# Start-up scheduling on TensorE and VectorE: filler matmuls in two waiting spells, and the second unit's down projection spread over more steps of the first body

A Trainium2 kernel in raw Bass, reviewed for correctness before it was run.

## The reference

~~~python
import numpy as np
import jax
import jax.numpy as jnp
def _softmax(x, axis=-1):
    return jax.nn.softmax(x, axis=axis)
def _gelu(x):
    return jax.nn.gelu(x, approximate=True)
def _silu(x):
    return jax.nn.silu(x)
def _sigmoid(x):
    return jax.nn.sigmoid(x)
def _layernorm(x, axis=-1, eps=1e-05):
    m = jnp.mean(x, axis=axis, keepdims=True)
    v = jnp.var(x, axis=axis, keepdims=True)
    return (x - m) / jnp.sqrt(v + eps)
def _scatter_add(tgt, idx, src, axis=0):
    return tgt.at[idx].add(src)
def _segment_sum(src, seg, n):
    return jax.ops.segment_sum(src, seg, n)
kernel_name = 'mk_recurrent_d1_jaxref_r8_2fecbe'
def setup_inputs(seed: int=0):
    np.random.seed(seed)
    _w = jnp.asarray
    def _L0_attn_setup():
        import jax, jax.numpy as jnp
        import numpy as np
        D = 128
        H = 16
        HD = D // H
        EPS = 1e-06
        def rms_norm(x, w):
            xf = x.astype(jnp.float32)
            rms = jnp.sqrt(jnp.mean(xf * xf, axis=-1, keepdims=True) + EPS)
            return (xf / rms * w.astype(jnp.float32)).astype(x.dtype)
        key = jax.random.key(seed)
        ks = jax.random.split(key, 6)
        B, S = (2, 256)
        x = jax.random.normal(ks[0], (B, S, D), dtype=jnp.float32)
        Wqkv = jax.random.normal(ks[1], (3 * D, D), dtype=jnp.float32) * (1.0 / np.sqrt(D))
        bqkv = jax.random.normal(ks[2], (3 * D,), dtype=jnp.float32) * 0.02
        Wproj = jax.random.normal(ks[3], (D, D), dtype=jnp.float32) * (1.0 / np.sqrt(D))
        bproj = jax.random.normal(ks[4], (D,), dtype=jnp.float32) * 0.02
        qn_w = jnp.ones((HD,), dtype=jnp.float32)
        kn_w = jnp.ones((HD,), dtype=jnp.float32)
        return {'x': x, 'Wqkv': Wqkv, 'bqkv': bqkv, 'Wproj': Wproj, 'bproj': bproj, 'qn_w': qn_w, 'kn_w': kn_w}
    _L0_attn_in = _L0_attn_setup()
    def _L0_ffn_setup():
        import jax, jax.numpy as jnp
        import numpy as np
        DIM = 128
        HIDDEN = 384
        SCALE = 1.0 / 127.0
        def _dequant(w_int, dtype):
            return w_int.astype(dtype) * jnp.asarray(SCALE, dtype)
        key = jax.random.key(seed)
        k_x, k_g, k_u, k_d = jax.random.split(key, 4)
        x = jax.random.normal(k_x, (4, 256, DIM), dtype=jnp.float32)
        w_gate = jax.random.randint(k_g, (HIDDEN, DIM), -127, 128, dtype=jnp.int32)
        w_up = jax.random.randint(k_u, (HIDDEN, DIM), -127, 128, dtype=jnp.int32)
        w_down = jax.random.randint(k_d, (DIM, HIDDEN), -127, 128, dtype=jnp.int32)
        return {'x': x, 'w_gate': w_gate, 'w_up': w_up, 'w_down': w_down}
    _L0_ffn_in = _L0_ffn_setup()
    _d = {'L0_attn_x': _L0_attn_in['x'], 'L0_attn_Wqkv': _L0_attn_in['Wqkv'], 'L0_attn_bqkv': _L0_attn_in['bqkv'], 'L0_attn_Wproj': _L0_attn_in['Wproj'], 'L0_attn_bproj': _L0_attn_in['bproj'], 'L0_attn_qn_w': _L0_attn_in['qn_w'], 'L0_attn_kn_w': _L0_attn_in['kn_w'], 'L0_ffn_w_gate': _L0_ffn_in['w_gate'], 'L0_ffn_w_up': _L0_ffn_in['w_up'], 'L0_ffn_w_down': _L0_ffn_in['w_down']}
    _x0 = _d['L0_attn_x']
    _d['L0_attn_x'] = jax.random.normal(jax.random.fold_in(jax.random.key(seed), 1), (4, 1024, 128), dtype=_x0.dtype)
    del _x0
    return _d
def reference(L0_attn_x, L0_attn_Wqkv, L0_attn_bqkv, L0_attn_Wproj, L0_attn_bproj, L0_attn_qn_w, L0_attn_kn_w, L0_ffn_w_gate, L0_ffn_w_up, L0_ffn_w_down):
    def _L0_attn_ref(x, Wqkv, bqkv, Wproj, bproj, qn_w, kn_w):
        import jax, jax.numpy as jnp
        import numpy as np
        D = 128
        H = 16
        HD = D // H
        EPS = 1e-06
        def rms_norm(x, w):
            xf = x.astype(jnp.float32)
            rms = jnp.sqrt(jnp.mean(xf * xf, axis=-1, keepdims=True) + EPS)
            return (xf / rms * w.astype(jnp.float32)).astype(x.dtype)
        B, S, _ = x.shape
        qkv = x @ Wqkv.T + bqkv
        qkv = qkv.reshape(B, S, 3, H, HD)
        q, k, v = (qkv[:, :, 0], qkv[:, :, 1], qkv[:, :, 2])
        q = rms_norm(q, qn_w)
        k = rms_norm(k, kn_w)
        q = q.transpose(0, 2, 1, 3)
        k = k.transpose(0, 2, 1, 3)
        v = v.transpose(0, 2, 1, 3)
        scale = 1.0 / np.sqrt(HD)
        scores = jnp.einsum('bhsd,bhtd->bhst', q, k) * scale
        attn = jax.nn.softmax(scores, axis=-1)
        out = jnp.einsum('bhst,bhtd->bhsd', attn, v)
        out = out.transpose(0, 2, 1, 3).reshape(B, S, D)
        return out @ Wproj.T + bproj
    def _L0_ffn_ref(x, w_gate, w_up, w_down):
        import jax, jax.numpy as jnp
        import numpy as np
        DIM = 128
        HIDDEN = 384
        SCALE = 1.0 / 127.0
        def _dequant(w_int, dtype):
            return w_int.astype(dtype) * jnp.asarray(SCALE, dtype)
        wg = _dequant(w_gate, x.dtype)
        wu = _dequant(w_up, x.dtype)
        wd = _dequant(w_down, x.dtype)
        gate = jnp.einsum('bsd,hd->bsh', x, wg)
        up = jnp.einsum('bsd,hd->bsh', x, wu)
        h = jax.nn.silu(gate) * up
        return jnp.einsum('bsh,dh->bsd', h, wd)
    x = L0_attn_x
    xn = _layernorm(x, axis=-1)
    s = _L0_attn_ref(xn, L0_attn_Wqkv, L0_attn_bqkv, L0_attn_Wproj, L0_attn_bproj, L0_attn_qn_w, L0_attn_kn_w)
    g = _silu(_L0_ffn_ref(xn, L0_ffn_w_gate, L0_ffn_w_up, L0_ffn_w_down))
    x = x + s * g
    return x
_drawn_inputs = setup_inputs
def setup_inputs(seed=0):
    import zlib
    import numpy as np
    out = dict(_drawn_inputs(seed))
    spreads = {'L0_attn_qn_w': (1.0, 0.2), 'L0_attn_kn_w': (1.0, 0.2)}
    factors = {}
    for name, (base, spread) in spreads.items():
        noise = np.random.default_rng([zlib.crc32(name.encode()), seed]).standard_normal(out[name].shape)
        drawn = base * np.exp(spread * noise) if base else spread * noise
        out[name] = jnp.asarray(drawn.astype(out[name].dtype))
    for name, factor in factors.items():
        out[name] = (out[name] * factor).astype(out[name].dtype)
    return out
~~~

## The kernel before

This version passed the check below.

Parts that the change does not touch are left out, as marked.

~~~python
from contextlib import ExitStack
import concourse.bass as bass
from concourse import mybir
F32 = mybir.dt.float32
BF16 = mybir.dt.bfloat16
I32 = mybir.dt.int32
U32 = mybir.dt.uint32
ALU = mybir.AluOpType
ACT = mybir.ActivationFunctionType
AX_X = mybir.AxisListType.X
AX_XY = mybir.AxisListType.XY
P = 128
D = 128
H = 16
HD = D // H
HIDDEN = 384
HC = HIDDEN // P
B, S = 4, 1024
UNIT = 512
T = UNIT // P
UNITS = B * S // UNIT
QUADS = H // 4
KT = S // P
STEPS = QUADS * KT
GROUPS = 2 * STEPS
PARTS = 3
ROWS = PARTS * PARTS * HD
KROWS = ROWS + PARTS
SRING = 3
PRING = 8
VW = 32
BLOCKS = UNIT // VW
LN_EPS = 1e-5
RMS_EPS = 1e-6
W_SCALE = 1.0 / 127.0
SCORE_SCALE = HD ** -0.5
SAFE_BOUND = 60.0
RSQRT_MAGIC = 1597463007.0
POST_JOBS = [(2, "proj", 0)]
PREP_JOBS = [(7, "qkv", 0), (8, "qkv", 1), (9, "qkv", 2), (10, "qkv", 3)]
FFN_JOBS = [(4, "gate", 0), (5, "gate", 1), (6, "gate", 2), (12, "up", 0), (14, "up", 1), (16, "up", 2),
            (26, "down", 0)]
DOWN_STEPS = {20: 0, 22: 1, 24: 2, 26: 3}
X_T_STEP, K_T_STEP, K_SPLIT_STEP, Q_T_STEP, Q_SPLIT_STEP = 1, 17, 19, 21, 25
GENERAL_JOBS = [(0, "xT", 0)] + [(1 + t, "qkv", t) for t in range(T)] + [(5, "kT", 1), (6, "qT", 0)]
FIRST_JOBS = [(0, "xT", 0)] + [(1 + t, "qkv", t) for t in range(T)] + [(5, "qT", 0), (6, "kT", 1), (7, "down", 0), (8, "down", 1)]
SECOND_JOBS = GENERAL_JOBS
TANH_GATE_GROUP = 16
TANH_Y_GROUP = 60
LATE_TANH_GROUP = 8
LATE_G2_STEP = 6
X_STATS_STEPS = (26, 28, 29)
RMS_STEPS = {11: (0, 1), 12: (2,), 13: (3, 4)}
class Jobs:
    def __init__(self, jobs, before):
        self.order = [(name, arg) for _, name, arg in sorted(jobs)]
        self.steps = [step for step, _, _ in sorted(jobs)]
        self.before = before
    def free(self, name, arg=0):
        return self.before + self.order.index((name, arg))
    def filled(self, name, arg=0):
        return self.before + self.order.index((name, arg)) + 1
    def at(self, step):
        return [job for job, s in zip(self.order, self.steps) if s == step]
def jobs_of(post, prep, before):
    return Jobs(POST_JOBS * post + (PREP_JOBS + FFN_JOBS) * prep, before)
N_GENERAL, N_POST, N_FIRST = len(GENERAL_JOBS), len(POST_JOBS), len(FIRST_JOBS)
N_NEXT = len(PREP_JOBS) + len(FFN_JOBS)
LAST_JOBS = Jobs(POST_JOBS, N_FIRST + (UNITS - 2) * N_NEXT + (UNITS - 1) * N_POST)
def slot_of(g):
    return 1 if g == GROUPS - 1 else g % SRING
def last_user(g):
    slot = slot_of(g)
    return next(k for k in range(g - 1, g - 6, -1) if slot_of(k % GROUPS) == slot)
def attention_ffn(nc, x, WqkvT, bqkv, WprojT, bproj, qn_w, kn_w, w_gateT, w_upT, w_downT, out, force_general=False):
    with ExitStack() as ctx:
        def sb(name, shape, dt=F32):
            return ctx.enter_context(nc.sbuf_tensor(name, shape, dt))
        def sem(name):
            return ctx.enter_context(nc.semaphore(name))
        q_rows = nc.dram_tensor("q_rows", (UNITS, H, HD, PARTS, UNIT), BF16, kind="Internal").ap()
        k_rows = nc.dram_tensor("k_rows", (B, PARTS, HD, H, S), BF16, kind="Internal").ap()
        shifts = nc.dram_tensor("shifts", (UNITS, PARTS, H, UNIT), BF16, kind="Internal").ap()
        scores = ctx.enter_context(nc.psum_tensor("scores", [P, SRING, 2, 512], F32))
        heads_o = ctx.enter_context(nc.psum_tensor("heads_o", [P, UNIT], F32))
        misc = ctx.enter_context(nc.psum_tensor("misc", [P, 512], F32))
        x_all = sb("x_all", [P, UNITS * T, D])
        g2_all = sb("g2_all", [P, UNITS * T, D])
        v_all = sb("v_all", [P, UNITS * T, D])
        k_ring = sb("k_ring", [KROWS, QUADS, 4, S], BF16)
        q_ring = sb("q_ring", [KROWS, QUADS, 4, UNIT], BF16)
        v_ring = sb("v_ring", [P, QUADS, KT, 4, VW])
        probs = sb("probs", [P, PRING, 2, UNIT])
        ident = sb("ident", [P, P])
        wqkv = sb("wqkv", [P, 3 * D])
        bqkv_b = sb("bqkv_b", [P, 3 * D])
        wproj = sb("wproj", [P, D])
        bproj_b = sb("bproj_b", [P, D])
        norm_w = sb("norm_w", [P, 2])
        norm_rows = sb("norm_rows", [1, 2, HD])
        bound = sb("bound", [1, HD + 2])
        unsafe = sb("unsafe", [1, 1], I32)
        w_ffn = sb("w_ffn", [P, 3, HIDDEN])
        early = probs[:].rearrange("p a b c -> p (a b c)")
        w_int = early[:, 0:3 * HIDDEN].bitcast(I32).rearrange("p (w h) -> p w h", w=3)
        zero_words = UNITS * PARTS * H * UNIT // P // 2
        zeros = early[:, 3 * HIDDEN:3 * HIDDEN + zero_words]
        early_at = [3 * HIDDEN + zero_words]
        stats = sb("stats", [P, UNITS * T, 6])
        mv = sb("mv", [P, UNITS * T, 2])
        ln_r = sb("ln_r", [P, UNITS * T])
        rs_x = sb("rs_x", [P, 2, P])
# ... lines 113 to 128 left out
        class Workspace:
            def __init__(self, tag, room, bank, n, parts=None):
                self.bank = bank
                self.xn = room(tag + "xn", [P, T, D])
                self.xT = room(tag + "xT", [P, UNIT])
# ... lines 134 to 155 left out
        class Sems:
            def __init__(self, tag, early=0):
                self.early = early
                self.filled = sem(tag + "filled")
                self.free = sem(tag + "free")
                self.xn_ready = sem(tag + "xn_ready")
                self.sq_ready = sem(tag + "sq_ready")
# ... lines 163 to 169 left out
        def tile(name, shape, dt=F32):
            return sb(name, shape, dt)[:]
        misc_ap = misc[:]
        first_ws = Workspace("a_", tile, misc_ap, 0)
        second_ws = Workspace("b_", early_room, scores[:, 0, 0, :], 1, second_parts)
        assert early_at[0] <= PRING * 2 * UNIT
# ... lines 176 to 181 left out
        ffn_filled = sem("ffn_filled")
        ffn_free = sem("ffn_free")
        xT_ready = sem("xT_ready")
        full_ready = sem("full_ready")
# ... lines 186 to 217 left out
        K_STORED = PARTS * 16
        Q_STORED = 16
        W_DMAS = 4
        FFN_DMAS = 5
        HEAD_DMAS = 2 * PARTS
        KQ_DMAS = 2 * PARTS + 1
        ENGINES = 5
# ... lines 225 to 230 left out
        def run_bodies(engine, body):
            before = N_FIRST
            body(0, jobs_of(0, 1, before), post=False, prep=True, first=True)
            before += N_NEXT
            step = N_NEXT + N_POST
            with engine.Fori(0, UNITS - 3) as k:
                body(k + 1, jobs_of(1, 1, k * step + before), post=True, prep=True, first=False)
            before += (UNITS - 3) * step
            with engine.Fori(0, 2) as k:
                body(k + UNITS - 2, jobs_of(1, 0, k * N_POST + before), post=True, prep=False, first=False)
        first_jobs, second_jobs = Jobs(FIRST_JOBS, 0), Jobs(SECOND_JOBS, 0)
        def general_path(engine, run):
            engine.wait_ge(bound_ready, 1)
# ... lines 244 to 248 left out
        def _(sp):
# ... lines 250 to 290 left out
            def run_general():
# ... lines 292 to 299 left out
                with sp.Fori(0, UNITS) as u:
                    with sp.Fori(0, H) as h:
# ... lines 302 to 306 left out
                        for a in range(PARTS):
                            sp.dma_start(dst[:, a, :], shift_parts[:, a, :], allow_slow_non_contiguous=True
                                         ).then_inc(g_stored, 16)
                sp.wait_ge(g_stored, (UNITS * H + 1) * PARTS * 16)
# ... lines 311 to 331 left out
            load_k(0, slice(0, 4), 0, 4, kq_loaded[0])
            load_quads(0, range(1, QUADS), first=True)
            store_q(1, 0, second_ws, second)
            def body(i, jobs, post, prep, first):
# ... lines 336 to 352 left out
        def _(pool):
            nc.gpsimd.memset(ident[:], 0.0).then_inc(ident_zero, 1)
            pool.wait_ge(ident_zero, 1)
            nc.gpsimd.affine_select(out=ident[:], in_=ident[:], compare_op=ALU.not_equal, fill=1.0, base=0,
                                    pattern=[[-1, P]], channel_multiplier=1).then_inc(ident_ready, 1)
            pool.wait_ge(ident_ready, 1)
# ... lines 359 to 365 left out
            def square(jobs, ws, s):
                pool.wait_ge(s.free, jobs.filled("qkv", T - 1) + s.early)
                nc.gpsimd.tensor_tensor(ws.sq, ws.qk, ws.qk, ALU.mult).then_inc(s.sq_ready, 1)
            def norm(m, p, ws, s):
# ... lines 370 to 402 left out
            pool.wait_ge(ones_set, 1)
            pool.wait_ge(main.free, first_jobs.filled("qkv", T - 1))
            pool.wait_ge(second.free, second_jobs.filled("qkv", T - 1))
            load_v(0, first=True)
            norm(0, 0, first_ws, main)
            norm(1, 0, second_ws, second)
# ... lines 409 to 419 left out
            run_bodies(pool, body)
        @block.tensor
        def _(pe):
            def transposed(bank, tiles):
                for t, tile in enumerate(tiles):
                    last = nc.tensor.transpose(bank[:, t * P:(t + 1) * P], tile, ident[:])
                return last
            def prep_job(name, arg, p, jobs, ws, s):
                halves = [job for job, _ in jobs.order if job in ("kT", "qT")]
                need(pe, s.free, jobs.free(name, arg) + s.early)
                if name == "xT":
                    pe.wait_ge(s.xn_ready, p + 1)
                    last = transposed(ws.bank, [ws.xn[:, t, :] for t in range(T)])
                elif name == "qkv":
                    last = nc.tensor.matmul(ws.bank[:, 0:3 * D], ws.xT[:, arg * P:(arg + 1) * P], wqkv[:],
                                            start=True, stop=True)
                else:
                    pe.wait_ge(s.qkn_ready, 2 * p + 1 + halves.index(name))
                    last = transposed(ws.bank, [ws.qkn[:, t, arg * D:(arg + 1) * D] for t in range(T)])
                last.then_inc(s.filled, 1)
            def ffn_job(name, arg, i, jobs):
                need(pe, main.free, jobs.free(name, arg))
                if (name, arg) == ("gate", 0):
                    pe.wait_ge(xT_ready, i + 1)
                w = w_ffn[:, 0 if name == "gate" else 1, arg * P:(arg + 1) * P]
                nc.tensor.matmul(misc_ap, w, first_ws.xT, start=True, stop=True).then_inc(main.filled, 1)
            def down(tiles, jobs, arg=0):
                if tiles[0] == 0:
                    pe.wait_ge(main.free, jobs.free("down", arg))
                for t in tiles:
                    for c in range(HC):
                        last = nc.tensor.matmul(misc[:, t * D:(t + 1) * D], gate[:, c, t * P:(t + 1) * P],
                                                w_ffn[:, 2, c * D:(c + 1) * D], start=c == 0, stop=c == HC - 1)
                if tiles[-1] == T - 1:
                    last.then_inc(main.filled, 1)
            def project(i, jobs):
                need(pe, main.free, jobs.free("proj"))
                pe.wait_ge(attn_ready, i)
                for t in range(T):
                    last = nc.tensor.matmul(misc[:, t * D:(t + 1) * D], attnT[:, t * P:(t + 1) * P], wproj[:],
                                            start=True, stop=True)
                last.then_inc(main.filled, 1)
            pe.wait_ge(ident_ready, 1)
            pe.wait_ge(w_loaded, W_DMAS * 16)
            def run_general():
                with pe.Fori(0, UNITS) as u:
                    jobs = Jobs(GENERAL_JOBS, u * N_GENERAL)
                    for name, arg in jobs.order:
                        prep_job(name, arg, u, jobs, first_ws, general)
                with pe.Fori(0, UNITS * H) as n:
                    pe.wait_ge(g_loaded, (n + 1) * (HEAD_DMAS * 16))
                    for t in range(T):
                        if t < 2:
                            pe.wait_ge(g_shift, n + 1)
                        else:
                            pe.wait_ge(g_max, n * T + t - 1)
                        for half in range(2):
                            last = nc.tensor.matmul(scores[:, t % 2, half, :], q_ring[0:ROWS, 0, 0, t * P:(t + 1) * P],
                                                    k_ring[0:ROWS, 0, 0, half * 512:(half + 1) * 512],
                                                    start=True, stop=True)
                        last.then_inc(g_scores, 1)
                pe.drain().then_inc(g_over, 1)
            general_path(pe, run_general)
            def first_job(name, arg):
                prep_job(name, arg, 0, first_jobs, first_ws, main)
            def second_job(name, arg):
                prep_job(name, arg, 0, second_jobs, second_ws, second)
            def early_hidden(unit, which, banks):
                for c in range(HC):
                    last = nc.tensor.matmul(banks[c], w_ffn[:, which, c * P:(c + 1) * P],
                                            (first_ws, second_ws)[unit].xT, start=True, stop=True)
                last.then_inc(ffn_filled, 1)
            gates = [gate_banks[:, c, :] for c in range(HC)]
            first_job("xT", 0)
            second_job("xT", 0)
            for t in range(T):
                first_job("qkv", t)
                second_job("qkv", t)
            pe.wait_ge(w_ready, 1)
            early_hidden(0, 0, gates)
            early_hidden(0, 1, up_banks)
            first_job("qT", 0)
            second_job("kT", 1)
            first_job("kT", 1)
            pe.wait_ge(ffn_free, 1)
            early_hidden(1, 0, gates)
            second_job("qT", 0)
            pe.wait_ge(ffn_free, 2)
            down(range(T), first_jobs)
            early_hidden(1, 1, up_banks)
            pe.wait_ge(ffn_free, 4)
            down([0, 1], first_jobs, 1)
            def score_group(g, i, first):
                q, t, pair = g // (2 * KT), g // 2 % KT, g % 2
                if first and g == 0:
                    pe.wait_ge(second.free, N_GENERAL)
                if g % (2 * KT) == 0:
                    pe.wait_ge(kq_loaded[q], (i + 1) * (KQ_DMAS * 16))
                if not first or last_user(g) >= 0:
                    pe.wait_ge(probs_ready, i * GROUPS + last_user(g) + 1)
                for k in range(2):
                    j = 2 * pair + k
                    last = nc.tensor.matmul(scores[:, slot_of(g), k, :], k_ring[:, q, j, t * P:(t + 1) * P],
                                            q_ring[:, q, j, :], start=True, stop=True)
                last.then_inc(scores_ready, 1)
            def weigh_v(n, i):
                q, t = n // KT, n % KT
                if t == 0:
                    pe.wait_ge(v_loaded[q], i + 1)
                    need(pe, o_free, i * QUADS + q)
                pe.wait_ge(probs_ready, i * GROUPS + 2 * n + 2)
                for j in range(4):
                    last = nc.tensor.matmul(heads_o[j * VW:(j + 1) * VW, :], v_ring[:, q, t, j, :],
                                            probs[:, (2 * n + j // 2) % PRING, j % 2, :],
                                            start=t == 0, stop=t == KT - 1)
                last.then_inc(probs_used, 1)
            def body(i, jobs, post, prep, first):
                score_group(0, i, first)
                for n in range(STEPS):
                    score_group(2 * n + 1, i, first)
                    if not prep and n < STEPS - 1:
                        score_group(2 * n + 2, i, first)
                    if n > 0:
                        weigh_v(n - 1, i)
                    elif post:
                        weigh_v(STEPS - 1, i - 1)
                    if prep and n < STEPS - 1:
                        score_group(2 * n + 2, i, first)
                    for name, arg in jobs.at(n):
                        if (n, name, arg) in PREP_JOBS:
                            prep_job(name, arg, i + 1, jobs, first_ws, main)
                        elif name == "proj":
                            project(i, jobs)
                        elif name != "down":
                            ffn_job(name, arg, i, jobs)
                    if prep and n in DOWN_STEPS:
                        down([DOWN_STEPS[n]], jobs)
                    if first and n < 2:
                        down([2 + n], first_jobs, 1)
            run_bodies(pe, body)
            weigh_v(STEPS - 1, UNITS - 1)
            project(UNITS, LAST_JOBS)
        @block.scalar
        def _(act):
            act.dma_start(norm_rows[0:1, 0, :], qn_w[0:1, 0:HD]).then_inc(norm_loaded, 16)
            act.dma_start(norm_rows[0:1, 1, :], kn_w[0:1, 0:HD]).then_inc(norm_loaded, 16)
            act.dma_start(wqkv[:], WqkvT).then_inc(w_loaded, 16)
            act.dma_start(bqkv_b[:], bqkv.partition_broadcast(P)).then_inc(w_loaded, 16)
            act.dma_start(norm_w[:, 0:1], qn_w.rearrange("a p -> p a")).then_inc(w_loaded, 16)
            act.dma_start(norm_w[:, 1:2], kn_w.rearrange("a p -> p a")).then_inc(w_loaded, 16)
            act.dma_start(w_int[:, 0, :], w_gateT).then_inc(ffn_loaded, 16)
            act.dma_start(w_int[:, 1, :], w_upT).then_inc(ffn_loaded, 16)
            act.dma_start(w_int[:, 2, :], w_downT).then_inc(ffn_loaded, 16)
            act.dma_start(wproj[:], WprojT).then_inc(ffn_loaded, 16)
            act.dma_start(bproj_b[:], bproj.partition_broadcast(P)).then_inc(ffn_loaded, 16)
            def run_general():
                act.drain().then_inc(g_over, 1)
            general_path(act, run_general)
            def square(jobs, ws, s):
                act.wait_ge(s.free, jobs.filled("qkv", T - 1))
                nc.scalar.activation(ws.sq, ws.qk, ACT.Square).then_inc(s.sq_ready, 1)
            def early_gate_tanh(unit):
                act.wait_ge(ffn_filled, 2 * unit + 1)
                need(act, ffn_free, 2 * unit)
                nc.scalar.activation(tanh_gate[:], gate_banks, ACT.Tanh, scale=0.5).then_inc(gate_tanh_done, 1)
            def gate_tanh(jobs):
                act.wait_ge(main.free, jobs.filled("gate", HC - 1))
                nc.scalar.activation(tanh_gate[:], gate[:], ACT.Tanh, scale=0.5).then_inc(gate_tanh_done, 1)
            def y_tanh(jobs, arg=0):
                act.wait_ge(main.free, jobs.filled("down", arg))
                nc.scalar.activation(tanh_y[:], y[:], ACT.Tanh, scale=0.5).then_inc(y_tanh_done, 1)
            def first_part(n, m, ws):
                act.wait_ge(full_ready, n + 1)
                nc.scalar.activation(ws.parts[:, m, 0, :], ws.full, ACT.Copy).then_inc(part_ready, 1)
            square(first_jobs, first_ws, main)
            square(second_jobs, second_ws, second)
            early_gate_tanh(0)
            for n, (m, ws) in enumerate(((0, first_ws), (1, second_ws), (1, first_ws), (0, second_ws))):
                if n == 3:
                    early_gate_tanh(1)
                first_part(n, m, ws)
            y_tanh(first_jobs)
            act.wait_ge(second.q_split, 1)
            def body(i, jobs, post, prep, first):
                for g in range(GROUPS):
                    if g == TANH_GATE_GROUP and prep:
                        gate_tanh(jobs)
                    if g == LATE_TANH_GROUP and first:
                        y_tanh(first_jobs, 1)
                    if g == TANH_Y_GROUP and prep:
                        y_tanh(jobs)
                    act.wait_ge(scores_ready, i * GROUPS + g + 1)
                    if not first or g >= PRING:
                        act.wait_ge(probs_used, i * STEPS + (g - PRING) // 2 + 1)
                    nc.scalar.activation(probs[:, g % PRING, :, :], scores[:, slot_of(g), :, :], ACT.Exp,
                                         scale=SCORE_SCALE).then_inc(probs_ready, 1)
            run_bodies(act, body)
        @block.vector
        def _(dve):
            def rsqrt(x_, y_, t_, piece=None):
# ... lines 620 to 691 left out
            def weighted(m, ws):
                return nc.vector.tensor_scalar(ws.full, ws.bank, norm_w[:, m:m + 1], None, ALU.mult)
            def other_parts(m, ws, early_k=False):
                nc.vector.tensor_tensor(ws.rest, ws.full, ws.parts[:, m, 0, :], ALU.subtract)
# ... lines 696 to 700 left out
                return nc.vector.tensor_tensor(ws.parts[:, m, 2, :], ws.rest, ws.parts[:, m, 1, :], ALU.subtract)
            def split(m, ws, free, done):
                weighted(m, ws).then_inc(free, 1)
                dve.drain()
                nc.vector.tensor_copy(ws.parts[:, m, 0, :], ws.full)
                dve.drain()
                other_parts(m, ws).then_inc(done, 1)
            def prep_job(name, arg, u, p, jobs, ws, s):
                dve.wait_ge(s.filled, jobs.filled(name, arg))
                if name == "xT":
                    nc.vector.tensor_copy(ws.xT, ws.bank).then_inc(s.free, 1)
                elif name == "qkv":
                    nc.vector.tensor_tensor(ws.qk[:, arg, :], ws.bank[:, 0:2 * D], bqkv_b[:, 0:2 * D], ALU.add)
                    nc.vector.tensor_tensor(v_all[:, bass.ds(u * T + arg, 1), :],
                                            ws.bank[:, 2 * D:3 * D].unsqueeze(1),
                                            bqkv_b[:, 2 * D:3 * D].unsqueeze(1), ALU.add).then_inc(s.free, 1)
                elif name == "kT":
                    need(dve, s.k_stored, (p + s.early) * K_STORED)
                    split(arg, ws, s.free, s.k_split)
                else:
                    need(dve, s.q_stored, (p + s.early) * Q_STORED)
                    split(arg, ws, s.free, s.q_split)
            def ffn_job(name, arg, u, jobs):
                dve.wait_ge(main.filled, jobs.filled(name, arg))
                if name == "gate":
                    nc.vector.tensor_copy(gate[:, arg, :], misc_ap).then_inc(main.free, 1)
                elif name == "up":
                    dve.wait_ge(gate_tanh_done, u + 1)
                    nc.vector.scalar_tensor_tensor(tanh_gate[:, arg, :], tanh_gate[:, arg, :], 1.0, gate[:, arg, :],
                                                   ALU.add, ALU.mult)
                    dve.drain()
                    nc.vector.scalar_tensor_tensor(gate[:, arg, :], tanh_gate[:, arg, :], 0.5, misc_ap,
                                                   ALU.mult, ALU.mult).then_inc(main.free, 1)
                else:
                    nc.vector.tensor_copy(y[:], misc_ap).then_inc(main.free, 1)
            def early_gates(unit):
                dve.wait_ge(gate_tanh_done, unit + 1)
                nc.vector.scalar_tensor_tensor(tanh_gate[:], tanh_gate[:], 1.0, gate_banks, ALU.add, ALU.mult
                                               ).then_inc(ffn_free, 1)
                dve.drain()
            def early_ups(unit):
                dve.wait_ge(ffn_filled, 2 * unit + 2)
                for c in range(HC):
                    last = nc.vector.scalar_tensor_tensor(gate[:, c, :], tanh_gate[:, c, :], 0.5, up_banks[c],
                                                          ALU.mult, ALU.mult)
                last.then_inc(ffn_free, 1)
            def gate_of_y(u):
                dve.wait_ge(y_tanh_done, u + 1)
# ... lines 749 to 763 left out
            def join(i, jobs):
# ... lines 765 to 767 left out
                nc.vector.tensor_tensor(joined_t, misc[:].rearrange("p (t c) -> p t c", t=T),
                                        bproj_b[:].unsqueeze(1).broadcast_to([P, T, D]), ALU.add
                                        ).then_inc(main.free, 1)
                dve.drain()
                nc.vector.scalar_tensor_tensor(joined_t, joined_t, 0.5, g2_all[:, tiles, :], ALU.mult, ALU.mult)
# ... lines 773 to 779 left out
            nc.vector.tensor_reduce(bound[0:1, HD:HD + 1], bound[0:1, 0:HD], AX_X, ALU.max,
                                    apply_absolute_value=True)
            dve.drain()
            nc.vector.tensor_scalar(bound[0:1, HD + 1:HD + 2], bound[0:1, HD:HD + 1],
# ... lines 784 to 790 left out
            def run_general():
                dve.wait_ge(w_loaded, W_DMAS * 16)
                nc.vector.engine_nop().then_inc(general.free, 1)
                nc.vector.engine_nop().then_inc(g_shift, 1)
                dve.wait_ge(x_rest, (UNITS - 2) * 16)
# ... lines 796 to 805 left out
                with dve.Fori(0, UNITS * H) as n:
                    for t in range(T):
                        dve.wait_ge(g_scores, n * T + t + 1)
                        nc.vector.tensor_reduce(row_max[:, t:t + 1], scores[:, t % 2, :, :], AX_XY, ALU.max
                                                ).then_inc(g_max, 1)
                    dve.drain()
                    dve.wait_ge(g_stored, (n + 1) * (PARTS * 16))
                    nc.vector.tensor_scalar(shift_parts[:, 0, :], row_max[:], -1.0, None, ALU.mult)
                    dve.drain()
                    nc.vector.scalar_tensor_tensor(shift_rest[:], row_max[:], -1.0, shift_parts[:, 0, :],
                                                   ALU.mult, ALU.subtract)
                    dve.drain()
                    nc.vector.tensor_copy(shift_parts[:, 1, :], shift_rest[:])
                    dve.drain()
                    nc.vector.tensor_tensor(shift_parts[:, 2, :], shift_rest[:], shift_parts[:, 1, :],
                                            ALU.subtract).then_inc(g_shift, 1)
                dve.drain().then_inc(g_over, 1)
            general_path(dve, run_general)
            def first_job(name, arg):
                prep_job(name, arg, 0, 0, first_jobs, first_ws, main)
            def second_job(name, arg):
                prep_job(name, arg, 1, 0, second_jobs, second_ws, second)
            def early_weighted(name, m, jobs, ws, s):
                dve.wait_ge(s.filled, jobs.filled(name, m))
                weighted(m, ws).then_inc(s.free, 1)
                dve.drain().then_inc(full_ready, 1)
            def early_parts(n, m, ws, done):
                dve.wait_ge(part_ready, n + 1)
                other_parts(m, ws, early_k=m == 1).then_inc(done, 1)
                dve.drain()
            norm_x(0, first_ws, main)
            norm_x(1, second_ws, second)
            dve.wait_ge(w_loaded, W_DMAS * 16)
            first_job("xT", 0)
            second_job("xT", 0)
            for t in range(T):
                first_job("qkv", t)
                second_job("qkv", t)
            sum_squares(0, first_ws, main)
            sum_squares(0, second_ws, second)
            nc.vector.tensor_scalar(rs_x[:], rs_t[:], 1.0 / HD, RMS_EPS, ALU.mult, ALU.add)
            dve.drain()
            rsqrt(rs_x[:], rs_y[:], rs_t[:])
            nc.vector.engine_nop().then_inc(main.rms_ready, 1)
            nc.vector.engine_nop().then_inc(second.rms_ready, 1)
            early_gates(0)
            early_weighted("qT", 0, first_jobs, first_ws, main)
            early_weighted("kT", 1, second_jobs, second_ws, second)
            early_parts(0, 0, first_ws, main.q_split)
            early_weighted("kT", 1, first_jobs, first_ws, main)
            early_ups(0)
            early_parts(2, 1, first_ws, main.k_split)
            early_gates(1)
            dve.wait_ge(second.k_split, 1)
            early_weighted("qT", 0, second_jobs, second_ws, second)
            ffn_job("down", 0, 0, first_jobs)
            early_ups(1)
            gate_of_y(0)
            dve.wait_ge(x_rest, (UNITS - 2) * 16)
            x_sums(range(2 * T, 3 * T))
            x_rsqrt(range(2 * T, 3 * T))
            ffn_job("down", 1, 1, first_jobs)
            def body(i, jobs, post, prep, first):
                for n in range(STEPS):
                    if n == 0 and post:
                        take_heads(QUADS - 1, i - 1)
                    if n == 0 and prep:
                        norm_x(i + 2, first_ws, main)
                        dve.drain()
                    if n and n % KT == 0:
                        if n == KT and first:
                            dve.wait_ge(second.k_stored, K_STORED)
                            dve.wait_ge(second.q_stored, Q_STORED)
                        take_heads(n // KT - 1, i)
                    for name, arg in jobs.at(n):
                        if (n, name, arg) in PREP_JOBS:
                            prep_job(name, arg, i + 2, i + 1, jobs, first_ws, main)
                        elif name == "proj":
                            join(i, jobs)
                        else:
                            ffn_job(name, arg, i + 2, jobs)
                    if prep and n == X_T_STEP:
                        transposed_x()
                    elif prep and n == K_T_STEP:
                        transposed_qk(1, i + 1)
                    elif prep and n == K_SPLIT_STEP:
                        split_transposed(1, main.k_stored, (i + 1) * K_STORED, main.k_split)
                    elif prep and n == Q_T_STEP:
                        transposed_qk(0, i + 1)
                    elif prep and n == Q_SPLIT_STEP:
                        split_transposed(0, main.q_stored, (i + 1) * Q_STORED, main.q_split)
                    if n in RMS_STEPS and prep:
                        for piece in RMS_STEPS[n]:
                            rms(piece, i + 1, main)
                    if first and n == LATE_G2_STEP:
                        gate_of_y(1)
                    if first and n in X_STATS_STEPS:
                        half = (UNITS - 3) * T // 2
                        if n == X_STATS_STEPS[0]:
                            x_sums(range(3 * T, 3 * T + half))
                        elif n == X_STATS_STEPS[1]:
                            x_sums(range(3 * T + half, UNITS * T))
                        else:
                            x_rsqrt(range(3 * T, UNITS * T))
                if prep:
                    gate_of_y(i + 2)
            run_bodies(dve, body)
            take_heads(QUADS - 1, UNITS - 1)
            join(UNITS, LAST_JOBS)
def kernel(**inputs):
    import numpy as np
    import concourse.bacc as bacc
    from concourse.bass_utils import run_bass_kernel_spmd
    w_down = inputs["L0_ffn_w_down"]
    laid_out = {
        "x": inputs["L0_attn_x"],
        "WqkvT": inputs["L0_attn_Wqkv"].T,
        "bqkv": inputs["L0_attn_bqkv"],
        "WprojT": np.asarray(inputs["L0_attn_Wproj"]).T.reshape(QUADS, 4, HD, D).transpose(1, 0, 2, 3).reshape(D, D),
        "bproj": inputs["L0_attn_bproj"],
        "qn_w": np.tile(np.asarray(inputs["L0_attn_qn_w"]), H)[None, :],
        "kn_w": np.tile(np.asarray(inputs["L0_attn_kn_w"]), H)[None, :],
        "w_gateT": inputs["L0_ffn_w_gate"].T,
        "w_upT": inputs["L0_ffn_w_up"].T,
        "w_downT": np.asarray(w_down).reshape(D, HC, P).transpose(2, 1, 0).reshape(P, HC * D),
    }
    nc = bacc.Bacc("TRN2", target_bir_lowering=False, num_devices=1)
    arrays, args = {}, []
    for name, a in laid_out.items():
        a = np.ascontiguousarray(a)
        arrays[f"in_{name}"] = a
        args.append(nc.dram_tensor(f"in_{name}", a.shape, mybir.dt.from_np(a.dtype), kind="ExternalInput").ap())
    out = nc.dram_tensor("out_0", (B, S, D), F32, kind="ExternalOutput").ap()
    attention_ffn(nc, *args, out)
    r = run_bass_kernel_spmd(nc, [arrays], core_ids=[0])
    return r.results[0]["out_0"]
~~~

## The change

The start-up phase leaves TensorE waiting on other engines twice. The change fills those spells with throwaway matmuls of `ident` and `wqkv` into PSUM banks that are idle at that point, so the array clock does not fall back. It also moves one more tile of unit 1's down projection into the first attention body, so scoring starts sooner. VectorE's copy of that result moves from before the body to step 2, so its normalisation and transpose for unit 2 need not wait for it.

~~~diff
--- before.py
+++ after.py
@@ -47,8 +47,9 @@
 SECOND_JOBS = GENERAL_JOBS
 TANH_GATE_GROUP = 16
 TANH_Y_GROUP = 60
 LATE_TANH_GROUP = 8
+LATE_Y_STEP = 2
 LATE_G2_STEP = 6
 X_STATS_STEPS = (26, 28, 29)
 RMS_STEPS = {11: (0, 1), 12: (2,), 13: (3, 4)}
 class Jobs:
@@ -488,8 +489,11 @@
                 for c in range(HC):
                     last = nc.tensor.matmul(banks[c], w_ffn[:, which, c * P:(c + 1) * P],
                                             (first_ws, second_ws)[unit].xT, start=True, stop=True)
                 last.then_inc(ffn_filled, 1)
+            def keep_warm(n, bank):
+                for _ in range(n):
+                    nc.tensor.matmul(bank[:, 0:3 * D], ident[:], wqkv[:], start=True, stop=True)
             gates = [gate_banks[:, c, :] for c in range(HC)]
             first_job("xT", 0)
             second_job("xT", 0)
             for t in range(T):
@@ -497,8 +501,10 @@
                 second_job("qkv", t)
             pe.wait_ge(w_ready, 1)
             early_hidden(0, 0, gates)
             early_hidden(0, 1, up_banks)
+            pe.wait_ge(main.free, first_jobs.free("qT"))
+            keep_warm(6, misc_ap)
             first_job("qT", 0)
             second_job("kT", 1)
             first_job("kT", 1)
             pe.wait_ge(ffn_free, 1)
@@ -506,10 +512,12 @@
             second_job("qT", 0)
             pe.wait_ge(ffn_free, 2)
             down(range(T), first_jobs)
             early_hidden(1, 1, up_banks)
+            pe.wait_ge(ffn_free, 3)
+            keep_warm(3, gates[0])
             pe.wait_ge(ffn_free, 4)
-            down([0, 1], first_jobs, 1)
+            down([0], first_jobs, 1)
             def score_group(g, i, first):
                 q, t, pair = g // (2 * KT), g // 2 % KT, g % 2
                 if first and g == 0:
                     pe.wait_ge(second.free, N_GENERAL)
@@ -553,10 +561,10 @@
                         elif name != "down":
                             ffn_job(name, arg, i, jobs)
                     if prep and n in DOWN_STEPS:
                         down([DOWN_STEPS[n]], jobs)
-                    if first and n < 2:
-                        down([2 + n], first_jobs, 1)
+                    if first and n < 3:
+                        down([1 + n], first_jobs, 1)
             run_bodies(pe, body)
             weigh_v(STEPS - 1, UNITS - 1)
             project(UNITS, LAST_JOBS)
         @block.scalar
@@ -863,9 +871,8 @@
             gate_of_y(0)
             dve.wait_ge(x_rest, (UNITS - 2) * 16)
             x_sums(range(2 * T, 3 * T))
             x_rsqrt(range(2 * T, 3 * T))
-            ffn_job("down", 1, 1, first_jobs)
             def body(i, jobs, post, prep, first):
                 for n in range(STEPS):
                     if n == 0 and post:
                         take_heads(QUADS - 1, i - 1)
@@ -896,8 +903,10 @@
                         split_transposed(0, main.q_stored, (i + 1) * Q_STORED, main.q_split)
                     if n in RMS_STEPS and prep:
                         for piece in RMS_STEPS[n]:
                             rms(piece, i + 1, main)
+                    if first and n == LATE_Y_STEP:
+                        ffn_job("down", 1, 1, first_jobs)
                     if first and n == LATE_G2_STEP:
                         gate_of_y(1)
                     if first and n in X_STATS_STEPS:
                         half = (UNITS - 3) * T // 2
~~~

## The check

The check is the build for the chip, then a run in the instruction-level simulator with its race detector on. The run must end, and the outputs must be finite and agree with the reference within bounds. The ways it can end:

A. it passes
B. a data race: two accesses to the same memory (SBUF, PSUM or DRAM) that nothing orders, a PSUM bank conflict among them
C. a semaphore race: a wait that different increments can meet, or an increment or clear that is not ordered with a wait and can change what the wait sees
D. deadlock or hang: instructions wait on each other for ever, whether the build finds the cycle, the simulator stops, or the run times out
E. NaN or inf turns up in an output or on the way
F. wrong values: finite, but they differ from the reference by more than the check allows
G. a read of memory that was never written or still holds another tile's data, or an access out of bounds
H. the build refuses the kernel: no space, an operand or instruction that the hardware rules do not allow, or a check of the builder such as low-precision accumulation
I. the chip stops the program with an error

## The review, before the run

**Filler into `misc`.** The earlier readers of this bank are VectorE's xT copy and qkv additions for unit 0.
- `FIRST_JOBS` orders xT 0, qkv 1–4, qT 5, kT 6, down 7 and 8. `first_jobs.free("qT")` is therefore 5, reached only when the fourth qkv read has completed.
- `first_job("qT", 0)` already waited on that value, so the new wait adds no dependency.
- The six matmuls carry no increment. The transposes that follow rewrite all 512 columns before `main.filled` reaches 6, so no reader sees the filler.
- Write after write stays on TensorE. The Trainium skill's PSUM page says matmuls complete in program order.
- `up_banks` cannot include `misc`. The original wrote unit 0's up result and then the qT transposes without waiting for `early_ups(0)`.

**Filler into `gates[0]`.** ScalarE reads this bank in `early_gate_tanh`, and VectorE reads it in `early_gates`.
- Increments of `ffn_free` are gates(0) 1, ups(0) 2, gates(1) 3, ups(1) 4, all from VectorE.
- Value 3 follows the VectorE read, which itself waited for `gate_tanh_done` 2. Both readers have finished.
- While the filler runs, VectorE may read the second workspace's bank, `misc` or `up_banks`. The existing sequence already needs these to be distinct from the gate banks.
- Later writes to the bank are `score_group` matmuls with `start=True` on the same engine.

**Hang at the new wait.** `early_gates(1)` needs `ffn_filled` 3 and ScalarE's earlier `first_part` calls. Those need only transposes that TensorE issued before the wait. Nothing needs a later TensorE instruction.

**Down projection of unit 1.** Tile 0 runs before the body and waits for `main.free` 8. `down([1 + n], first_jobs, 1)` for n = 0, 1, 2 covers tiles 1–3. Only tile 3 increments, giving `main.filled` 9. Each tile is a closed accumulation group in its own columns. `gate` is not rewritten until VectorE sees fill 10, and TensorE's gate job at step 4 waits for `main.free` 9.

**VectorE copy at step 2.** The wait for fill 9 is met after TensorE's step 2: group 6 needs `probs_ready` 4, and `weigh_v(1)` also needs 4. ScalarE does groups 0–7 before `y_tanh(first_jobs, 1)` blocks at group 8 on `main.free` 9. No cycle results. `gate_of_y(1)` at step 6 waits for `y_tanh_done` 2, so it follows. `y` is overwritten only after `gate_of_y(0)`, which had waited for the first tanh.

**Least trusted place: ordering lost by moving that wait.** `norm_x(2)` and `transposed_x()` used to run after fill 9.
- The visible readers of `first_ws.xn` and `first_ws.xT` ahead of these writes are the xT transpose, the qkv matmuls and `early_hidden(0, …)`. VectorE has already waited for `ffn_filled` 2 and `main.filled` 8, which cover all of them.
- `x_rsqrt` is now followed directly by `norm_x`, whose body is not shown. The removed copy contained no drain and its wait did not follow the statistics, so it gave no proper same-engine ordering. A drain or a covering wait must already exist for the earlier version to be clean.
- A hidden alias of `xn` or `xT` with store buffers cannot be ruled out entirely. However, `a_xn` and `a_xT` are their own allocations, and the aliased second parts are guarded explicitly at n = `KT`.

**Operands and numerics.** The filler is fp32 [128×128] by [128×384], the same form as a qkv job, and fills 1536 bytes of a bank. `ident` and `wqkv` are both waited for at the top of the TensorE block and are finite. Results are unchanged, because each tile's arithmetic is the same.

**Loops.** Only body 0 has `first=True`, so dynamic trips see the same counts. `N_FIRST` stays 9.

Chances: A 0.90, B 0.04, C 0.01, D 0.02, E 0.005, F 0.01, G 0.005, H 0.005, I 0.005.

Forecast: A.

## The result

The version passed the check.

## An earlier try

An earlier version of this change failed with a data race:

~~~text
RaceCondition: Single-core race (core 0)
WRITE(a_xT) without proper synchronization with prior op READ(a_xT) which is PE instruction #64, but this WRITE is only synchronized with PE instructions through #61.
Prior Instruction I-1136 :  PE Matmult out=[dt.float32@scores_set+512:[[3072, 128], [1, 512]]] in=[dt.float32@a_xT_set:[[512, 128], [1, 512]], dt.float32@ident_set:[[128, 128], [1, 128]]] start_tensor_calc=True stop_tensor_calc=True tile_size=(128, 128) tile_position=(0, 0) 
Current Instruction I-4219 : DVE StreamTranspose out=[dt.float32@a_xT_set:[[512, 32], [128, 4], [1, 32]]] in=[dt.float32@a_xn_set:[[512, 32], [128, 4], [1, 32]]] 
~~~

From that version to this one:

~~~diff
--- before.py
+++ after.py
@@ -486,30 +486,30 @@
             def second_job(name, arg):
                 prep_job(name, arg, 0, second_jobs, second_ws, second)
             def early_hidden(unit, which, banks):
                 for c in range(HC):
                     last = nc.tensor.matmul(banks[c], w_ffn[:, which, c * P:(c + 1) * P],
                                             (first_ws, second_ws)[unit].xT, start=True, stop=True)
                 last.then_inc(ffn_filled, 1)
             def keep_warm(n, bank):
                 for _ in range(n):
-                    nc.tensor.matmul(bank, ident[:], first_ws.xT, start=True, stop=True)
+                    nc.tensor.matmul(bank[:, 0:3 * D], ident[:], wqkv[:], start=True, stop=True)
             gates = [gate_banks[:, c, :] for c in range(HC)]
             first_job("xT", 0)
             second_job("xT", 0)
             for t in range(T):
                 first_job("qkv", t)
                 second_job("qkv", t)
             pe.wait_ge(w_ready, 1)
             early_hidden(0, 0, gates)
             early_hidden(0, 1, up_banks)
             pe.wait_ge(main.free, first_jobs.free("qT"))
-            keep_warm(5, misc_ap)
+            keep_warm(6, misc_ap)
             first_job("qT", 0)
             second_job("kT", 1)
             first_job("kT", 1)
             pe.wait_ge(ffn_free, 1)
             early_hidden(1, 0, gates)
             second_job("qT", 0)
             pe.wait_ge(ffn_free, 2)
             down(range(T), first_jobs)
             early_hidden(1, 1, up_banks)
~~~

## Which parts matter

Each of these was run through the same check:

- the change without its part at lines 501 to 501 (from `first_job("qT", 0)`) of the kernel before: passed the check
- the change without its part at lines 510 to 511 (from `pe.wait_ge(ffn_free, 4)`) of the kernel before: passed the check

## Why

The riskiest place is the one the earlier try hit: moving `ffn_job("down", 1, 1, first_jobs)` from before the body to `LATE_Y_STEP` (step 2). In the kernel before, that call made VectorE wait for `main.filled` 9 ahead of step 0. Fill 9 is raised by tile 3 of unit 1's down projection, so it covered every earlier TensorE instruction. After the move, `norm_x(i + 2, first_ws, main)` at step 0 and `transposed_x()` at `X_T_STEP` (1) run before that wait.

In the earlier try, `keep_warm` read `first_ws.xT`. Its message names TensorE instruction #64 as the unordered read and #61 as the last one VectorE was ordered behind. Counting matmuls and transposes in code order, starting at 1 and leaving out waits:

- The two xT jobs end at 8, the eight qkv jobs at 16 and `early_hidden(0, …)` at 22.
- Five fillers end at 27, three transpose jobs at 39 and `early_hidden(1, 0, gates)` at 42.
- `second_job("qT", 0)` ends at 46, `down(range(T), first_jobs)` at 58 and `early_hidden(1, 1, up_banks)` at 61.
- The three fillers into `gates[0]` are 62 to 64.

Instruction 61 raises `ffn_filled` to 4, which `early_ups(1)` waits for. That is VectorE's last order against TensorE before step 1. The fillers carry no increment and come after it, so the overwrite of `a_xT` was open. The message's output offset, `scores_set+512` with a full row of 512, agrees with `gates[0]` being the second half of score slot 0.

The present filler reads `ident[:]` and `wqkv[:]`. In the lines shown, `ident` is built once and `wqkv` is loaded once, before TensorE's opening waits. With no later writer, a filler that signals nobody leaves no hazard on its inputs. The remaining readers of `first_ws.xT` shown ahead of that overwrite are `early_hidden(0, …)` and earlier instructions, all at or below 22 in the count above.

The first filler writes `misc`. `pe.wait_ge(main.free, first_jobs.free("qT"))` waits for 5, which is one xT and four qkv reads by VectorE. The qT transposes then rewrite all 512 columns before `main.filled` reaches 6. Without that wait the filler could overwrite `misc` under a qkv read (not run).

The second filler writes `gates[0]` after `pe.wait_ge(ffn_free, 3)`. Value 3 comes from `early_gates(1)`, which itself waited for ScalarE's second tanh, so both readers are done. `second_ws.bank` is `scores[:, 0, 0, :]`, a different bank from offset 512. Waiting only for 2 would let the filler overwrite gate results still to be read (not run). The next writers of that bank are score matmuls on the same engine.

Down tiles are covered once each: `down([0], first_jobs, 1)`, then `down([1 + n], first_jobs, 1)` for n = 0, 1, 2. Only tile 3 increments, so fill 9 is raised at TensorE's step 2. The guard `n < 3` and the index `1 + n` must move together. With the old `n < 2`, tile 3 would never run and VectorE would wait for 9 for ever (not run).

There is no cycle. At step 2 TensorE needs at most `probs_ready` 4, and ScalarE reaches `y_tanh(first_jobs, 1)` only at group 8. VectorE frees `misc` at step 2, ahead of TensorE's gate job at step 4, which needs `main.free` 9.

Each filler, with its wait, was left out in turn and the check still passed, so neither is needed for correctness. The second of these runs covers line 511 as well, so it also put back `down([0, 1], first_jobs, 1)` and computed tile 1 twice with the same values. No run left out the moved copy, or moved it with both fillers absent. The body of `norm_x` is among the lines left out, so its same-engine ordering rests on the pass.

## On a chip

A pass says nothing of whether the fillers keep the array clock up. The Trainium skill's page "TensorE: Matmul & The Clock Gate" describes a free-running activity window of about 3.4 µs, so whether six and three matmuls bridge the waits is a matter for a profile on the chip, and nothing shown settles it.

## The review in hindsight

The forecast was right. The deciding step was the paragraph "ordering lost by moving that wait". It named `norm_x(2)` and `transposed_x()` as the writes that had lost fill 9, then listed the readers of `first_ws.xT` and matched them to waits VectorE had already made. The earlier try failed at exactly that place: its last three fillers were further readers of `xT`, issued after the last matmul that VectorE waits for before the overwrite.

One gap is real. The filler's inputs were checked only for form and for being loaded: "`ident` and `wqkv` are both waited for at the top of the TensorE block and are finite." Who writes them later was not asked. For the inputs of an instruction without an increment that question matters, and the lines shown answer it: neither tensor has a later writer there.

The review named `ffn_filled` 2 and `main.filled` 8 as the covering waits. `early_ups(1)` also waits for `ffn_filled` 4, the strongest of the three and the point that the earlier try's #61 marks.

## What to carry to other kernels

A filler instruction with no increment is still a reader of its inputs and a writer of its bank. Give it inputs that nothing writes later, or make sure an increment carried by a later matmul or a drain on TensorE, not by a nop alone, is waited for before they are rewritten. Check its bank in the same way for readers that have not finished. When a wait moves later, list every read and write that now comes before it and every instruction on the other engine that only that wait covered. Numbering the other engine's instructions up to the last increment still waited for shows which reads are left open.
